# A change to a kernel

A Trainium2 kernel in Tile for eight cores. Each change is traced through the code before it is run; then its result is given, and at the end why.

## The reference

~~~python
import numpy as np
import jax
import jax.numpy as jnp
def _softmax(x, axis=-1):
    return jax.nn.softmax(x, axis=axis)
def _gelu(x):
    return jax.nn.gelu(x, approximate=True)
def _silu(x):
    return jax.nn.silu(x)
def _sigmoid(x):
    return jax.nn.sigmoid(x)
def _layernorm(x, axis=-1, eps=1e-05):
    m = jnp.mean(x, axis=axis, keepdims=True)
    v = jnp.var(x, axis=axis, keepdims=True)
    return (x - m) / jnp.sqrt(v + eps)
def _scatter_add(tgt, idx, src, axis=0):
    return tgt.at[idx].add(src)
def _segment_sum(src, seg, n):
    return jax.ops.segment_sum(src, seg, n)
kernel_name = 'mk_prb_d1_jaxref_r8_14e9fd'
def setup_float32(seed: int=0):
    np.random.seed(seed)
    _w = jnp.asarray
    def _L0_attn_setup():
        import jax, jax.numpy as jnp
        import numpy as np
        B, T = (4, 256)
        D_MODEL = 128
        N_HEADS = 8
        HEAD_DIM = 32
        KV_LRANK = 64
        def _orthogonalize_per_head(w):
            chunks = w.reshape(N_HEADS, HEAD_DIM, D_MODEL)
            def ns(m):
                A = m @ m.T
                Bm = 1.5 * jnp.eye(HEAD_DIM, dtype=m.dtype) - 0.5 * A
                return Bm @ m
            return jax.vmap(ns)(chunks).reshape(w.shape)
        key = jax.random.key(0)
        ks = jax.random.split(key, 6)
        def lin(k, out_dim, in_dim):
            bound = 1.0 / np.sqrt(in_dim)
            return jax.random.uniform(k, (out_dim, in_dim), jnp.float32, -bound, bound)
        Wq = _orthogonalize_per_head(lin(ks[0], N_HEADS * HEAD_DIM, D_MODEL))
        return {'x': jax.random.normal(ks[1], (B, T, D_MODEL), jnp.float32), 'Wq': Wq, 'Wkv_down': lin(ks[2], KV_LRANK, D_MODEL), 'Wk_up': lin(ks[3], N_HEADS * HEAD_DIM, KV_LRANK), 'Wv_up': lin(ks[4], N_HEADS * HEAD_DIM, KV_LRANK), 'Wo': lin(ks[5], D_MODEL, N_HEADS * HEAD_DIM)}
    _L0_attn_in = _L0_attn_setup()
    def _L0_ffn_setup():
        import jax, jax.numpy as jnp
        import numpy as np
        TOP_K = 2
        key = jax.random.key(0)
        ks = jax.random.split(key, 5)
        B, T, D, F, E = (2, 256, 128, 512, 8)
        x = jax.random.normal(ks[0], (B, T, D), dtype=jnp.float32)
        router_w = jax.random.normal(ks[1], (D, E + 1), dtype=jnp.float32) * 0.02
        router_b = jax.random.normal(ks[2], (E + 1,), dtype=jnp.float32) * 0.02
        w1 = jax.random.normal(ks[3], (E, D, F), dtype=jnp.float32) * 0.02
        w2 = jax.random.normal(ks[4], (E, F, D), dtype=jnp.float32) * 0.02
        return {'x': x, 'router_w': router_w, 'router_b': router_b, 'w1': w1, 'w2': w2}
    _L0_ffn_in = _L0_ffn_setup()
    _d = {'L0_attn_x': _L0_attn_in['x'], 'L0_attn_Wq': _L0_attn_in['Wq'], 'L0_attn_Wkv_down': _L0_attn_in['Wkv_down'], 'L0_attn_Wk_up': _L0_attn_in['Wk_up'], 'L0_attn_Wv_up': _L0_attn_in['Wv_up'], 'L0_attn_Wo': _L0_attn_in['Wo'], 'L0_ffn_router_w': _L0_ffn_in['router_w'], 'L0_ffn_router_b': _L0_ffn_in['router_b'], 'L0_ffn_w1': _L0_ffn_in['w1'], 'L0_ffn_w2': _L0_ffn_in['w2']}
    _x0 = _d['L0_attn_x']
    _d['L0_attn_x'] = jax.random.normal(jax.random.fold_in(jax.random.key(0), 1), (4, 1024, 128), dtype=_x0.dtype)
    del _x0
    return _d
def reference_float32(L0_attn_x, L0_attn_Wq, L0_attn_Wkv_down, L0_attn_Wk_up, L0_attn_Wv_up, L0_attn_Wo, L0_ffn_router_w, L0_ffn_router_b, L0_ffn_w1, L0_ffn_w2):
    def _L0_attn_ref(x, Wq, Wkv_down, Wk_up, Wv_up, Wo):
        import jax, jax.numpy as jnp
        import numpy as np
        B, T = (4, 256)
        D_MODEL = 128
        N_HEADS = 8
        HEAD_DIM = 32
        KV_LRANK = 64
        def _orthogonalize_per_head(w):
            chunks = w.reshape(N_HEADS, HEAD_DIM, D_MODEL)
            def ns(m):
                A = m @ m.T
                Bm = 1.5 * jnp.eye(HEAD_DIM, dtype=m.dtype) - 0.5 * A
                return Bm @ m
            return jax.vmap(ns)(chunks).reshape(w.shape)
        b, t, _ = x.shape
        q = (x @ Wq.T).reshape(b, t, N_HEADS, HEAD_DIM)
        kv_latent = x @ Wkv_down.T
        k = (kv_latent @ Wk_up.T).reshape(b, t, N_HEADS, HEAD_DIM)
        v = (kv_latent @ Wv_up.T).reshape(b, t, N_HEADS, HEAD_DIM)
        scale = HEAD_DIM ** (-0.5)
        scores = jnp.einsum('bqhd,bkhd->bhqk', q, k) * scale
        attn = jax.nn.softmax(scores, axis=-1)
        out = jnp.einsum('bhqk,bkhd->bqhd', attn, v)
        out = out.reshape(b, t, N_HEADS * HEAD_DIM)
        return out @ Wo.T
    def _L0_ffn_ref(x, router_w, router_b, w1, w2):
        import jax, jax.numpy as jnp
        import numpy as np
        TOP_K = 2
        E = w1.shape[0]
        logits = x @ router_w + router_b
        probs = jax.nn.softmax(logits, axis=-1)
        top_v, top_i = jax.lax.top_k(probs, TOP_K)
        gates = jnp.sum(jax.nn.one_hot(top_i, E + 1, dtype=x.dtype) * top_v[..., None], axis=-2)
        h = jax.nn.gelu(jnp.einsum('btd,edf->ebtf', x, w1), approximate=False)
        y = jnp.einsum('ebtf,efd->ebtd', h, w2)
        out = jnp.einsum('bte,ebtd->btd', gates[..., :E], y) + gates[..., E:] * x
        return out
    x = L0_attn_x
    xn = _layernorm(x, axis=-1)
    x = x + _L0_attn_ref(xn, L0_attn_Wq, L0_attn_Wkv_down, L0_attn_Wk_up, L0_attn_Wv_up, L0_attn_Wo) + _L0_ffn_ref(xn, L0_ffn_router_w, L0_ffn_router_b, L0_ffn_w1, L0_ffn_w2)
    return x
_drawn_inputs = setup_float32
def setup_float32(seed=0):
    import zlib
    import numpy as np
    out = dict(_drawn_inputs(seed))
    spreads = {}
    factors = {'L0_attn_Wq': 7.567,
     'L0_attn_Wkv_down': 7.632,
     'L0_attn_Wk_up': 7.562,
     'L0_attn_Wv_up': 6.046,
     'L0_attn_Wo': 6.062,
     'L0_ffn_router_b': 36.296,
     'L0_ffn_w1': 45.68,
     'L0_ffn_w2': 41.517,
     'L0_ffn_router_w': 8.0}
    for name, (base, spread) in spreads.items():
        noise = np.random.default_rng([zlib.crc32(name.encode()), seed]).standard_normal(out[name].shape)
        drawn = base * np.exp(spread * noise) if base else spread * noise
        out[name] = jnp.asarray(drawn.astype(out[name].dtype))
    for name, factor in factors.items():
        out[name] = (out[name] * factor).astype(out[name].dtype)
    return out
def setup_inputs():
    return {k: jnp.asarray(v).astype(jnp.bfloat16) for k, v in setup_float32(0).items()}
def reference(**inputs):
    out = reference_float32(**{k: v.astype(jnp.float32) for k, v in inputs.items()})
    return jax.tree.map(lambda v: v.astype(jnp.bfloat16), out)
~~~

## The kernel

This version passes the check below.

~~~python
from contextlib import ExitStack
import heapq
from concourse import mybir
import concourse.bass as bass
from concourse.kernels.custom_comms.operand import get_peer_info
from concourse.libnrt import PhysicalAddress
from concourse.masks import make_identity
from concourse.replica_groups import logical_to_physical_core_id
dt = mybir.dt
AF = mybir.ActivationFunctionType
ALU = mybir.AluOpType
AX = mybir.AxisListType
F32, BF, FH = dt.float32, dt.bfloat16, dt.float16
SCALE = 32 ** -0.5
ENGINES = {mybir.EngineType.PE, mybir.EngineType.Activation, mybir.EngineType.DVE, mybir.EngineType.Pool}
EULER = 2.718281828459045
def input_shard_spec():
    return {"L0_attn_x": (("core_a", "core_b"), "hbm", None)}
class Hold:
    def __init__(self, tag):
        self.tag, self.slot, self.want = tag, None, None
class Task:
    def __init__(self, **kw):
        self.__dict__.update(kw)
        self.end = None
class Sched:
    CROSS, SAME, SWITCH, URGENT, STARVE, BIAS = 0.2, 0.06, 0.105, 0.0, 0.3, 0.8
    def __init__(self, slots):
        self.free = {tag: [0.0] * n for tag, n in slots.items()}
        self.tasks = []
    def hold(self, tag):
        return Hold(tag)
    def add(self, eng, dur, fn, deps=(), prio=50, take=None, give=None, mode=0, after=0.0, feeds=None, half=None, self_arg=False):
        t = Task(eng=eng, dur=dur, fn=fn, deps=list(deps), prio=prio, take=take, give=give, mode=mode,
                 after=after, idx=len(self.tasks), feeds=feeds, half=half, sink=None, self_arg=self_arg)
        for d in t.deps:
            if d.feeds == eng and d.sink is None:
                d.sink = t
        self.tasks.append(t)
        return t
    def slot(self, t, now):
        ok = [i for i, x in enumerate(self.free[t.take.tag]) if x is not None and x <= now and t.take.want in (None, i)]
        return min(ok, key=lambda i: self.free[t.take.tag][i]) if ok else None
    def pick_pe(self, ready, mode, backlog, now):
        crit = [t for t in ready if t.prio < 10 and t.feeds is None]
        if crit:
            return crit[0]
        fill = [t for t in ready if t.feeds is None]
        best = {}
        for t in ready:
            if t.feeds is None or t.feeds in best:
                continue
            if t.half is not None and not (
                    mode == 1 or self.open_half == 1 - t.half or backlog["DVE"] < self.STARVE
                    or sum(x is not None and x <= now for x in self.free[t.take.tag]) > 1):
                continue
            best[t.feeds] = t
        slack = {}
        for f, t in best.items():
            slack[f] = backlog[f] - t.dur - (self.SWITCH if t.mode != mode else 0) - self.CROSS - (self.BIAS if f == "DVE" else 0)
        urgent = [f for f in best if slack[f] < self.URGENT]
        if urgent:
            return best[min(urgent, key=lambda f: slack[f])]
        same = [best[f] for f in ("DVE", "ACT") if f in best and best[f].mode == mode]
        if same:
            return same[0]
        same = [t for t in fill if t.mode == mode]
        if same:
            return same[0]
        if fill:
            return fill[0]
        for f in ("DVE", "ACT"):
            if f in best:
                return best[f]
        return None
    def run(self):
        todo = {}
        for t in self.tasks:
            todo.setdefault(t.eng, []).append(t)
        for q in todo.values():
            q.sort(key=lambda t: (t.prio, t.idx))
        idle = {e: 0.0 for e in todo}
        mode = 0
        now = 0.0
        left = len(self.tasks)
        fed = {"DVE": [], "ACT": []}
        self.open_half = None
        times = sorted({t.after for t in self.tasks})
        while left:
            for e, q in todo.items():
                if idle[e] > now:
                    continue
                ready = []
                for t in q:
                    if t.after > now or any(
                            d.end is None or d.end + (self.SAME if d.eng == e else self.CROSS) > now for d in t.deps):
                        continue
                    if t.take is not None and self.slot(t, now) is None:
                        continue
                    ready.append(t)
                    if e != "PE":
                        break
                if not ready:
                    continue
                t = ready[0]
                if e == "PE":
                    backlog = {}
                    for f in fed:
                        fed[f] = [x for x in fed[f] if x.end is None]
                        backlog[f] = max(0.0, idle[f] - now) + sum(x.dur for x in fed[f])
                    t = self.pick_pe(ready, mode, backlog, now)
                    if t is None:
                        continue
                if t.take is not None:
                    t.take.slot = self.slot(t, now)
                    self.free[t.take.tag][t.take.slot] = None
                dur = t.dur
                if e == "PE":
                    t.lead = 0 if self.open_half is None else 1 - self.open_half
                    if t.mode != 1 or t.mode != mode:
                        self.open_half, t.lead = None, 0
                    if t.half is not None:
                        if self.open_half == 1 - t.half:
                            dur, self.open_half = 0.02, None
                        else:
                            self.open_half = t.half
                    if t.mode != mode:
                        dur += self.SWITCH
                    mode = t.mode
                    if t.sink is not None:
                        fed[t.feeds].append(t.sink)
                t.end = now + dur
                idle[e] = t.end
                for x in (0.0, self.SAME, self.CROSS - 0.05, self.CROSS):
                    heapq.heappush(times, t.end + x)
                if t.give is not None:
                    self.free[t.give.tag][t.give.slot] = t.end + self.CROSS - 0.05
                t.fn(t) if t.self_arg else t.fn()
                q.remove(t)
                left -= 1
            while times and times[0] <= now + 1e-9:
                heapq.heappop(times)
            now = heapq.heappop(times) + 1e-9
def kernel(tc, ins, outs):
    nc = tc.nc
    out = outs[0]
    x = ins["L0_attn_x"]
    PE, ACT, DVE, POOL, SP = nc.tensor, nc.scalar, nc.vector, nc.gpsimd, nc.sync
    with ExitStack() as late, \
         tc.tile_pool(name="sb", bufs=1) as sb, \
         tc.tile_pool(name="pp", bufs=20) as pp, \
         tc.tile_pool(name="ps", bufs=1, space=bass.MemoryType.PSUM) as ps:
        slots = {"S": [ps.tile([128, 512], F32, name=f"S{i}") for i in range(3)],
                 "E": [ps.tile([128, 1024], F32, name=f"E{i}") for i in range(2)]}
        slots["S"].append(ps.tile([128, 512], F32, name="S3"))
        acc = slots["S"][3][:].rearrange("p (n d) -> p n d", n=4)
        def view(tag, i, dtype, width, rows=128):
            n = width // 2 if dtype in (BF, FH) else width
            ap = slots[tag][i][0:rows, 0:n]
            return ap.bitcast(dtype) if dtype in (BF, FH) else ap
        ACT.preload_act_table_set("natural_log_exp_and_others")
        x_own = sb.tile([128, 4, 128], BF, name="x_own")
        SP.dma_start(out=x_own[:], in_=x[0].rearrange("(p n) d -> p n d", p=128))
        x_peer = sb.tile([128, 4, 128], BF, name="x_peer")
        x_all = [x_own[:, n, :] for n in range(4)] + [x_peer[:, n, :] for n in range(4)]
        wku_r = sb.tile([128, 2, 64], BF, name="wku_r")
        SP.dma_start(out=wku_r[:], in_=ins["L0_attn_Wk_up"].rearrange("(j p) d -> p j d", p=128))
        wvu_r = sb.tile([128, 2, 64], BF, name="wvu_r")
        ACT.dma_start(out=wvu_r[:], in_=ins["L0_attn_Wv_up"].rearrange("(j p) d -> p j d", p=128))
        wkd = sb.tile([64, 128], BF, name="wkd")
        ACT.dma_start(out=wkd[:], in_=ins["L0_attn_Wkv_down"][:, :])
        wq_r = sb.tile([128, 2, 128], BF, name="wq_r")
        ACT.dma_start(out=wq_r[:], in_=ins["L0_attn_Wq"].rearrange("(j p) d -> p j d", p=128))
        rw = sb.tile([128, 9], BF, name="rw")
        SP.dma_start(out=rw[:], in_=ins["L0_ffn_router_w"][:, :])
        rb = sb.tile([1, 9], BF, name="rb")
        SP.dma_start(out=rb[:], in_=ins["L0_ffn_router_b"].rearrange("(a e) -> a e", a=1))
        w1 = sb.tile([128, 8, 512], BF, name="w1")
        w1v = ins["L0_ffn_w1"].rearrange("e d f -> d e f")
        for e in range(0, 8, 2):
            SP.dma_start(out=w1[:, e:e + 2, :], in_=w1v[:, e:e + 2])
        wo_r = sb.tile([128, 256], BF, name="wo_r")
        SP.dma_start(out=wo_r[:], in_=ins["L0_attn_Wo"][:, :])
        w2 = sb.tile([128, 8, 4, 128], BF, name="w2")
        w2v = ins["L0_ffn_w2"].rearrange("e (p c) d -> p e c d", c=4)
        SP.dma_start(out=w2[:, 0:4], in_=w2v[:, 0:4])
        SP.dma_start(out=w2[:, 4:8], in_=w2v[:, 4:8])
        with tc.manual_schedule(engines=ENGINES):
            wz = sb.tile([128, 512], BF, name="wz")
            DVE.memset(wz[:], 0.0)
            idb = sb.tile([128, 128], BF, name="idb")
            make_identity(nc, idb[:])
            epsb = sb.tile([128, 1], F32, name="epsb")
            DVE.memset(epsb[:], 1e-5)
            ones = sb.tile([128, 128], BF, name="ones")
            POOL.memset(ones[:], 1.0)
            wqT = sb.tile([128, 2, 128], FH, name="wqT")
            wkT = sb.tile([128, 2, 128], FH, name="wkT")
            idh = sb.tile([128, 128], FH, name="idh")
            POOL.tensor_copy(idh[:], idb[:])
            mask = sb.tile([128, 2], F32, name="mask")
            POOL.memset(mask[:], 0.0)
            kb = sb.tile([128, 2], F32, name="kb")
            POOL.memset(kb[:], 0.0)
            for r in range(4):
                POOL.memset(mask[32 * r:32 * r + 32, r % 2:r % 2 + 1], 1.0)
                POOL.memset(kb[32 * r:32 * r + 1, 1 - r % 2:2 - r % 2], 1.0)
            iot = sb.tile([128, 9], F32, name="iot")
            POOL.iota(iot[:], [[1, 9]], base=0, channel_multiplier=0, allow_small_or_imprecise_dtypes=True)
            mhalf = sb.tile([128, 4], F32, name="mhalf")
            POOL.memset(mhalf[:], -0.5)
            v = sb.tile([128, 8, 8, 33], FH, name="v")
            POOL.memset(v[:, :, :, 32:33], 1.0)
            nm = sb.tile([128, 4, 4, 128], FH, name="nm")
        every = [sb.tile([128, 8, 256], BF, name=f"every{k}") for k in range(2)]
        cc = late.enter_context(tc.collective(replica_groups=[list(range(8))], shared_outs=[x_peer[:], every[0][:], every[1][:]], sems=4))
        for arm in tc.SwitchCoreId([mybir.EngineType.Pool], n=128):
            first = arm.logical - arm.logical % 8
            there = PhysicalAddress.from_phys(logical_to_physical_core_id(first + (arm.logical % 8 ^ 1), arm.node_id_4))
            to, back = get_peer_info(arm.pa, there), get_peer_info(there, arm.pa)
            cc.remote_dma(x_peer[:].rearrange("p n d -> p (n d)"), x_own[:].rearrange("p n d -> p (n d)"), remote_sem=cc.sems[3],
                          pid=to.peer_pid, routing_id=to.peer_routing_id, dma_engine_mask=to.peer_dma_mask)
            cc.wait_inc(cc.sems[3], bin(back.peer_dma_mask).count("1"), acquire=[x_peer[:]])
        with tc.manual_schedule(engines=ENGINES):
            tw = slots["E"][1]
            def warm(k):
                for _ in range(k):
                    PE.matmul(tw[:, 0:512], wz[:, 0:128], wz[:], start=True, stop=True)
            st = sb.tile([128, 8, 6], F32, name="st")
            mv = sb.tile([128, 8, 2], F32, name="mv")
            rstd = sb.tile([128, 8], F32, name="rstd")
            lv = sb.tile([128, 8], F32, name="lv")
            nmr = sb.tile([128, 8], F32, name="nmr")
            xn = sb.tile([128, 8, 128], FH, name="xn")
            xnT = sb.tile([128, 1024], FH, name="xnT")
            xq = xnT[:, 0:512]
            def stats(g):
                for n in range(4 * g, 4 * g + 4):
                    DVE.bn_stats(st[:, n, :], x_all[n])
            def aggr(g):
                for n in range(4 * g, 4 * g + 4):
                    DVE.bn_aggr(mv[:, n, :], st[:, n, :])
            def root(g):
                s_ = slice(4 * g, 4 * g + 4)
                ACT.activation(lv[:, s_], mv[:, s_, 1], AF.Ln, bias=epsb[:])
                ACT.activation(rstd[:, s_], lv[:, s_], AF.Exp, scale=-0.5)
            def xn_dve(n):
                DVE.tensor_scalar(xn[:, n, :], x_all[n], mv[:, n, 0:1], rstd[:, n:n + 1], ALU.subtract, ALU.mult)
            def xn_act(n):
                ACT.activation(xn[:, n, :], x_all[n], AF.Identity, bias=nmr[:, n:n + 1], scale=rstd[:, n:n + 1])
            def mknmr(g):
                s_ = slice(4 * g, 4 * g + 4)
                DVE.scalar_tensor_tensor(nmr[:, s_], mv[:, s_, 0], -1.0, rstd[:, s_], ALU.mult, ALU.mult)
            warm(5)
            stats(0)
            aggr(0)
            t4 = view("S", 1, BF, 512)
            for n in range(2):
                PE.transpose(t4[:, n * 128:(n + 1) * 128], x_all[n], idb[:])
            t1 = view("S", 0, BF, 512, 64)
            for j in range(2):
                PE.transpose(t1[:, j * 128:(j + 1) * 128], wku_r[:, j, :], idb[:])
                PE.transpose(t1[:, 256 + j * 128:256 + (j + 1) * 128], wvu_r[:, j, :], idb[:])
            for n in range(2, 4):
                PE.transpose(t4[:, n * 128:(n + 1) * 128], x_all[n], idb[:])
            warm(1)
            xrT = sb.tile([128, 512], BF, name="xrT")
            wkvT = sb.tile([64, 512], BF, name="wkvT")
            DVE.tensor_copy(wkvT[:], t1)
            root(0)
            ACT.preload_act_table(AF.Gelu)
            t2 = view("S", 2, F32, 512)
            PE.matmul(t2, wkd[:], wkvT[:], start=True, stop=True)
            t0 = view("E", 0, BF, 256)
            t3 = [view("S", 3, FH, 256), view("E", 1, FH, 256)]
            wvT = sb.tile([128, 256], FH, name="wvT")
            lg = sb.tile([128, 6, 9], F32, name="lg")
            for n in range(3):
                xn_dve(n)
            POOL.tensor_scalar(xn[:, 3, :], x_all[3], mv[:, 3, 0:1], rstd[:, 3:4], ALU.subtract, ALU.mult)
            def t3_tp(k):
                for n in range(2 * k, 2 * k + 2):
                    PE.transpose(t3[k][:, n % 2 * 128:(n % 2 + 1) * 128], xn[:, n, :], idh[:])
            t3_tp(0)
            for j in range(2):
                PE.transpose(t0[:, j * 128:(j + 1) * 128], wq_r[:, j, :], idb[:])
            t3_tp(1)
            ACT.copy(wkT[:].rearrange("d g w -> d (g w)"), t2[:, 0:256])
            DVE.tensor_copy(xrT[:], t4)
            for k in range(2):
                DVE.tensor_copy(xnT[:, k * 256:(k + 1) * 256], t3[k])
            ACT.activation(wqT[:].rearrange("d g w -> d (g w)"), t0, AF.Copy, scale=SCALE)
            t5 = view("S", 0, F32, 96).rearrange("p (a b) -> p a b", a=6)
            for n in range(4):
                PE.matmul(t5[:, n, 0:9], xrT[:, n * 128:(n + 1) * 128], rw[:], start=True, stop=True)
            PE.matmul(t5[:, 4, 0:9], ones[:], rw[:], start=True, stop=True)
            PE.matmul(t5[:, 5, 0:9], ones[0:1, :], rb[:], start=True, stop=True)
            DVE.tensor_copy(lg[:], t5[:, :, 0:9])
            ACT.copy(wvT[:], t2[:, 256:512])
            sched = Sched({"S": 4, "E": 2})
            acc_hold = sched.hold("S")
            acc_hold.want = 3
            add = sched.add
            b49 = [128, 4, 9]
            lo, l1, l2, l3, u, ex, g1, g2, g, th_, den, num = [
                sb.tile(b49, F32, name=q) for q in ("lo", "l1", "l2", "l3", "u", "ex", "g1", "g2", "g", "th_", "den", "num")]
            m8 = sb.tile([128, 4, 8], F32, name="m8")
            i8 = sb.tile([128, 4, 8], dt.uint32, name="i8")
            i8f = sb.tile([128, 4, 2], F32, name="i8f")
            zs = sb.tile([128, 4], F32, name="zs")
            gb = sb.tile([128, 4, 8], BF, name="gb")
            gT = sb.tile([8, 512], BF, name="gT")
            G = sb.tile([128, 8, 512], BF, name="G")
            hT = sb.tile([128, 8, 4, 512], BF, name="hT")
            mx = sb.tile([128, 4, 2, 4, 2], F32, name="mx")
            woT = sb.tile([128, 2, 128], FH, name="woT")
            qall = sb.tile([128, 4, 512], FH, name="qall")
            qT = [qall[:, p, :] for p in range(4)]
            qA = [sb.tile([128, 512], FH, name=f"qA{p}") for p in range(4)]
            kT = [sb.tile([128, 1024], FH, name=f"kT{p}") for p in range(4)]
            gdram = nc.dram_tensor("gdram", [8, 512], BF)
            def f():
                POOL.tensor_tensor(l1[:], lg[:, 4:5, :].to_broadcast(b49), mv[:, 0:4, 0:1].to_broadcast(b49), ALU.mult)
                POOL.tensor_tensor(l2[:], lg[:, 0:4, :], l1[:], ALU.subtract)
                POOL.tensor_tensor(l3[:], l2[:], rstd[:, 0:4].unsqueeze(2).to_broadcast(b49), ALU.mult)
                POOL.tensor_tensor(lo[:], l3[:], lg[:, 5:6, :].to_broadcast(b49), ALU.add)
            r_lo = add("Pool", 0.8, f, prio=0)
            def f():
                for n in range(4):
                    DVE.max(m8[:, n, :], lo[:, n, :])
            r_mx = add("DVE", 0.31, f, [r_lo], prio=1)
            r_u = add("Pool", 0.3, lambda: POOL.tensor_tensor(u[:], lo[:], m8[:, :, 0:1].to_broadcast(b49), ALU.subtract), [r_mx], prio=0)
            r_th = add("ACT", 0.2, lambda: ACT.activation(th_[:], u[:], AF.Tanh, scale=0.5), [r_u], prio=0)
            def f():
                POOL.tensor_scalar(den[:], th_[:], -1.0, 1.0, ALU.mult, ALU.add)
                POOL.tensor_scalar(num[:], th_[:], 1.0, None, ALU.add)
            r_dn = add("Pool", 0.5, f, [r_th], prio=0)
            r_rc = add("DVE", 0.3, lambda: DVE.reciprocal(den[:], den[:]), [r_dn], prio=1)
            r_ex = add("Pool", 0.3, lambda: POOL.tensor_tensor(ex[:], num[:], den[:], ALU.mult), [r_rc], prio=0)
            def f():
                for n in range(4):
                    DVE.max_index(i8[:, n, :], m8[:, n, :], lo[:, n, :])
                DVE.tensor_copy(i8f[:], i8[:, :, 0:2])
            r_mi = add("DVE", 0.4, f, [r_mx], prio=2)
            def f():
                ib = iot[:].unsqueeze(1).to_broadcast(b49)
                DVE.tensor_tensor(g1[:], ib, i8f[:, :, 0:1].to_broadcast(b49), ALU.is_equal)
                DVE.tensor_tensor(g2[:], ib, i8f[:, :, 1:2].to_broadcast(b49), ALU.is_equal)
            r_eq = add("DVE", 0.22, f, [r_mi], prio=2)
            def f():
                DVE.tensor_reduce(zs[:], ex[:], AX.X, ALU.add)
                DVE.reciprocal(zs[:], zs[:])
            r_zs = add("DVE", 0.26, f, [r_ex], prio=1)
            def f():
                POOL.tensor_tensor(g1[:], g1[:], g2[:], ALU.add)
                POOL.tensor_tensor(g1[:], ex[:], g1[:], ALU.mult)
                POOL.tensor_tensor(g[:], g1[:], zs[:].unsqueeze(2).to_broadcast(b49), ALU.mult)
                POOL.tensor_copy(gb[:], g[:, :, 0:8])
            r_g = add("Pool", 1.1, f, [r_eq, r_zs], prio=0)
            nmset = add("Pool", 1.75, lambda: POOL.memset(nm[:], 0.0), [r_g], prio=3)
            h = sched.hold("S")
            def f(h=h):
                for n in range(4):
                    PE.transpose(view("S", h.slot, BF, 512, 8)[:, n * 128:(n + 1) * 128], gb[:, n, :], idb[:])
            r_gt = add("PE", 0.3, f, [r_g], prio=1, take=h)
            def f(h=h):
                DVE.tensor_copy(gT[:], view("S", h.slot, BF, 512, 8))
                SP.dma_start(out=gdram[:, :], in_=gT[:])
                for e in range(0, 8, 2):
                    SP.dma_start(out=G[:, e:e + 2, :], in_=gdram[e:e + 2, :].flatten().rearrange("(a n) -> a n", a=1).to_broadcast([128, 1024]).rearrange("p (e t) -> p e t", e=2))
            r_gv = add("DVE", 0.33, f, [r_gt], prio=1, give=h)
            Gd = [add(f"DMA{i}", 4.4 + 0.8 * i, lambda: None, [r_gv]) for i in range(4)]
            def f():
                for n in range(4, 8):
                    DVE.bn_stats(st[:, n, :], x_all[n])
            o_st = add("DVE", 0.82, f, prio=4)
            o_ag = add("DVE", 0.3, lambda: aggr(1), [o_st], prio=4)
            def f():
                POOL.tensor_scalar(lv[:, 4:8], mv[:, 4:8, 1], 1e-5, None, ALU.add)
                POOL.tensor_tensor(rstd[:, 4:8], lv[:, 4:8], mhalf[:], ALU.pow)
            o_rs = add("Pool", 1.3, f, [o_ag], prio=1)
            o_xn = [add("DVE", 0.23, lambda n=n: xn_dve(n), [o_rs], prio=5) for n in range(4, 8)]
            h = sched.hold("S")
            def f(h=h):
                for n in range(4):
                    PE.transpose(view("S", h.slot, FH, 512)[:, n * 128:(n + 1) * 128], xn[:, 4 + n, :], idh[:])
            o_tp = add("PE", 0.3, f, o_xn, prio=2, take=h)
            o_xT = add("DVE", 0.33, lambda h=h: DVE.tensor_copy(xnT[:, 512:1024], view("S", h.slot, FH, 512)), [o_tp], prio=3, give=h)
            def mm_k(out, p, c):
                PE.matmul(out, wkT[:, p, :], xnT[:, c * 512:(c + 1) * 512], start=True, stop=True)
            def mm_q(out, p):
                PE.matmul(out, wqT[:, p, :], xq, start=True, stop=True)
            def k_out(p, sl, src):
                ACT.activation(kT[p][:, sl], src, AF.Identity, bias=kb[:, p % 2:p % 2 + 1], scale=mask[:, p % 2:p % 2 + 1])
            def proj_v(gr, deps, prio):
                h = sched.hold("E")
                def f():
                    for n in range(4):
                        PE.matmul(slots["E"][h.slot][:, n * 256:(n + 1) * 256], xnT[:, (4 * gr + n) * 128:(4 * gr + n + 1) * 128], wvT[:], start=True, stop=True)
                a = add("PE", 0.526, f, deps, prio=prio, take=h, feeds="ACT")
                return add("ACT", 0.91, lambda: ACT.copy(v[:, 4 * gr:4 * gr + 4, :, 0:32], slots["E"][h.slot][:].rearrange("k (n h w) -> k n h w", n=4, w=32)),
                           [a], prio=prio, give=h)
            q_ok, k_ok = {}, {}
            h = sched.hold("S")
            a = add("PE", 0.263, lambda h=h: mm_k(view("S", h.slot, F32, 512), 0, 0), [], prio=0, take=h)
            k_ok[0, 0] = add("ACT", 0.66, lambda h=h: k_out(0, slice(0, 512), view("S", h.slot, F32, 512)), [a], prio=0)
            k10 = add("ACT", 0.66, lambda h=h: k_out(1, slice(0, 512), view("S", h.slot, F32, 512)), [k_ok[0, 0]], prio=4, give=h)
            h = sched.hold("S")
            a = add("PE", 0.263, lambda h=h: mm_q(view("S", h.slot, F32, 512), 0), [], prio=1, take=h)
            q_ok[0] = add("DVE", 0.6, lambda h=h: DVE.tensor_scalar(qT[0], view("S", h.slot, F32, 512), mask[:, 0:1], None, ALU.mult), [a], prio=0)
            q_ok[1] = add("DVE", 0.6, lambda h=h: DVE.tensor_scalar(qT[1], view("S", h.slot, F32, 512), mask[:, 1:2], None, ALU.mult), [q_ok[0]], prio=4, give=h)
            LANE = 100.0
            h = sched.hold("E")
            a = add("PE", 0.263, lambda h=h: mm_k(slots["E"][h.slot][:, 0:512], 0, 1), [o_xT], prio=3, take=h, feeds="ACT")
            k_ok[0, 1] = add("ACT", 0.66, lambda h=h: k_out(0, slice(512, 1024), slots["E"][h.slot][:, 0:512]), [a], prio=3)
            k_ok[1, 0] = k_ok[1, 1] = add("ACT", 0.66, lambda h=h: k_out(1, slice(512, 1024), slots["E"][h.slot][:, 0:512]), [k_ok[0, 1], k10], prio=4, give=h)
            h = sched.hold("E")
            a = add("PE", 0.263, lambda h=h: mm_q(slots["E"][h.slot][:, 0:512], 1), [], prio=LANE + 9.5, take=h, feeds="ACT")
            for p in (2, 3):
                a = q_ok[p] = add("ACT", 0.48, lambda p=p, h=h: ACT.activation(qT[p], slots["E"][h.slot][:, 0:512], AF.Copy, scale=mask[:, p % 2:p % 2 + 1]),
                                  [a], prio=LANE + 9.5, give=h if p == 3 else None)
            h = sched.hold("E")
            def f(h=h):
                for c in range(2):
                    mm_k(slots["E"][h.slot][:, c * 512:(c + 1) * 512], 1, c)
            a = add("PE", 0.526, f, [o_xT], prio=LANE + 11.7, take=h, feeds="ACT")
            for p in (2, 3):
                a = k_ok[p, 0] = k_ok[p, 1] = add("ACT", 1.09, lambda p=p, h=h: k_out(p, slice(0, 1024), slots["E"][h.slot][:]), [a], prio=LANE + 11.7, give=h if p == 3 else None)
            v_ok = [proj_v(gr, [o_xT], LANE + 13 + gr - 0.2) for gr in range(2)]
            gate_ok = {}
            g_last = None
            for i in range(16):
                e, c2 = divmod(i, 2)
                h = sched.hold("E")
                def f(e=e, c2=c2, h=h):
                    for j in range(2):
                        PE.matmul(slots["E"][h.slot][:, j * 512:(j + 1) * 512],
                                  w1[:, e, :].rearrange("d (p c) -> d c p", c=4)[:, 2 * c2 + j, :], xq, start=True, stop=True)
                a = add("PE", 0.526, f, [], prio=LANE + i, take=h, feeds="ACT")
                g_last = add("ACT", 0.904, lambda e=e, c2=c2, h=h: ACT.activation(
                    hT[:, e, 2 * c2:2 * c2 + 2, :], slots["E"][h.slot][:].rearrange("p (c t) -> p c t", c=2), AF.Gelu), [a], prio=LANE + i, give=h)
                def f(e=e, c2=c2):
                    POOL.tensor_tensor(hT[:, e, 2 * c2:2 * c2 + 2, :], hT[:, e, 2 * c2:2 * c2 + 2, :],
                                       G[:, e, :].unsqueeze(1).to_broadcast([128, 2, 512]), ALU.mult)
                gate_ok[i] = add("Pool", 2.12, f, [g_last, Gd[e // 2]], prio=10 + i)
            first = [True]
            acc0 = []
            into = [[], []]
            def acc_mm(n, lhsT, rhs):
                PE.matmul(acc[:, n, :], lhsT, rhs, start=first[0], stop=False, skip_group_check=True)
                first[0] = False
            def acc_add(k, dur, f, deps, prio):
                a = add("PE", dur, f, deps + acc0, prio=prio if acc0 else 2, take=None if acc0 else acc_hold)
                if not acc0:
                    acc0.append(a)
                into[k].append(a)
            def ffn2(k, deps):
                for i in range(32):
                    e, c = divmod(i, 4)
                    def f(e=e, c=c):
                        for n in (2 * k, 2 * k + 1):
                            acc_mm(n, hT[:, e, c, n * 128:(n + 1) * 128], w2[:, e, c, :])
                    acc_add(k, 0.132, f, [gate_ok[2 * e + c // 2]] + deps, 5000 + 100 * k + i)
            ffn2(0, [])
            h = sched.hold("E")
            def f(h=h):
                for j in range(2):
                    PE.transpose(view("E", h.slot, BF, 256)[:, j * 128:(j + 1) * 128], wo_r[:, 128 * j:128 * j + 128], idb[:])
            w_t = add("PE", 0.15, f, [], prio=LANE + 15.5, take=h, feeds="ACT")
            w_ok = add("ACT", 0.3, lambda h=h: ACT.copy(woT[:].rearrange("a p d -> a (p d)"), view("E", h.slot, BF, 256)), [w_t], prio=LANE + 15.5, give=h)
            groups = [(p, tuple(range(4))) for p in range(2)] + [(p, ns) for ns in ((0, 1), (2, 3)) for p in (2, 3)]
            at = [sb.tile([128, 4, 2, 2, 32], FH, name=f"at{gr}") for gr in range(2)]
            n1 = [[] for _ in range(4)]
            wo_late = []
            sidx = 0
            xi = 0
            for p, ns in groups:
                w = 128 * len(ns)
                lo_t = 128 * ns[0]
                tag = f"{p}_{ns[0]}"
                reds = []
                order = [(n, c) for c in range(2) for n in ns] if p == 0 else [(n, c) for n in ns for c in range(2)]
                for n, c in order:
                    for hd in range(2):
                        h = sched.hold("S")
                        def f(p=p, n=n, c=c, hd=hd, h=h):
                            PE.matmul(view("S", h.slot, F32, 512), qT[p][64 * hd:64 * hd + 64, n * 128:(n + 1) * 128],
                                      kT[p][64 * hd:64 * hd + 64, c * 512:(c + 1) * 512], start=True, stop=True)
                        a = add("PE", 0.263, f, [q_ok[p], k_ok[p, c]], prio=10 + 0.01 * sidx, take=h, mode=1, feeds="DVE", half=hd)
                        def f(p=p, n=n, c=c, hd=hd, h=h):
                            DVE.tensor_reduce(mx[:, p, c, n, hd:hd + 1], view("S", h.slot, F32, 512), AX.X, ALU.max, negate=True)
                        reds.append(add("DVE", 0.598, f, [a], prio=10 + 0.01 * sidx, give=h))
                        sidx += 1
                def f(p=p, ns=ns):
                    s_ = slice(ns[0], ns[-1] + 1)
                    DVE.tensor_tensor(nm[:, p].rearrange("q n (a b) -> q n a b", a=2)[:, s_, :, 32 * (1 - p % 2)], mx[:, p, 0, s_], mx[:, p, 1, s_], ALU.min)
                fa = add("DVE", 0.08, f, reds + [nmset], prio=0)
                h = sched.hold("S")
                def f(p=p, ns=ns, h=h, w=w):
                    for j, n in enumerate(ns):
                        PE.transpose(view("S", h.slot, FH, w)[:, j * 128:(j + 1) * 128], nm[:, p, n, :], idh[:])
                fb = add("PE", 0.07 * len(ns), f, [fa], prio=0, take=h)
                def f(p=p, h=h, w=w, lo_t=lo_t):
                    DVE.tensor_tensor(qA[p][:, lo_t:lo_t + w], view("S", h.slot, FH, w), qT[p][:, lo_t:lo_t + w], ALU.add)
                fc = add("DVE", 0.09 + 0.06 * len(ns), f, [fb], prio=0, give=h)
                kpu = 4 // len(ns)
                xs, Ps = [], []
                for kt in range(0, 8, kpu):
                    h = sched.hold("E")
                    def f(t, p=p, kt=kt, h=h, kpu=kpu, lo_t=lo_t, w=w):
                        for j in range(kpu):
                            for hd in (t.lead, 1 - t.lead):
                                PE.matmul(slots["E"][h.slot][:, hd * 512 + j * w:hd * 512 + (j + 1) * w],
                                          kT[p][64 * hd:64 * hd + 64, (kt + j) * 128:(kt + j + 1) * 128],
                                          qA[p][64 * hd:64 * hd + 64, lo_t:lo_t + w], start=True, stop=True)
                    a = add("PE", 0.283, f, [fc, k_ok[p, 1]], prio=LANE + 20 + xi, take=h, mode=1, feeds="ACT", self_arg=True)
                    cell = {}
                    def f(h=h, kpu=kpu, w=w, cell=cell):
                        cell["P"] = pp.tile([128, 2, 512], BF, name="P")
                        ACT.activation(cell["P"][:], slots["E"][h.slot][:].rearrange("k (h t) -> k h t", h=2), AF.Exp)
                    x_ = add("ACT", 0.904 + (1.3 if xi == 0 else 0), f, [a, g_last], prio=LANE + 20 + xi, give=h)
                    xs.append(x_)
                    Ps.append(cell)
                    xi += 1
                hv = sched.hold("S")
                prev = None
                nu = len(xs)
                for i in range(nu):
                    def f(p=p, i=i, kpu=kpu, ns=ns, hv=hv, Ps=Ps, nu=nu, w=w):
                        av = view("S", hv.slot, F32, len(ns) * 66).rearrange("q (n h w) -> q n h w", n=len(ns), h=2)
                        P = Ps[i]["P"]
                        for j in range(kpu):
                            for m in range(len(ns)):
                                for hd in range(2):
                                    PE.matmul(av[:, m, hd, :], P[:, hd, j * w + m * 128:j * w + (m + 1) * 128], v[:, i * kpu + j, 4 * (p // 2) + p % 2 + 2 * hd, :],
                                              start=(i == 0 and j == 0 and m == 0 and hd == 0), stop=(i == nu - 1 and j == kpu - 1), skip_group_check=True)
                    deps = [xs[i], v_ok[0], v_ok[1]]
                    if i == 0:
                        deps.append(xs[nu - 3])
                    else:
                        deps.append(prev)
                    prev = add("PE", 0.2, f, deps, prio=5 if i == 0 else 50, take=hv if i == 0 else None)
                R = sb.tile([128, len(ns), 2], F32, name=f"R{tag}")
                def f(p=p, ns=ns, hv=hv, R=R):
                    av = view("S", hv.slot, F32, len(ns) * 66).rearrange("q (n h w) -> q n h w", n=len(ns), h=2)
                    DVE.reciprocal(R[:], av[:, :, :, 32])
                    DVE.tensor_tensor(at[p // 2][:, ns[0]:ns[-1] + 1, :, p % 2], av[:, :, :, 0:32], R[:].unsqueeze(3).to_broadcast([128, len(ns), 2, 32]), ALU.mult)
                n1[p].append(add("DVE", 0.25 + 0.075 * len(ns), f, [prev], prio=3, give=hv))
                if p % 2 == 0:
                    continue
                gr = p // 2
                aT = sb.tile([128, w], FH, name=f"aT{tag}")
                h = sched.hold("S")
                def f(ns=ns, h=h, w=w, gr=gr):
                    for j, n in enumerate(ns):
                        PE.transpose(view("S", h.slot, FH, w)[:, j * 128:(j + 1) * 128], at[gr][:, n].rearrange("q p h w -> q (p h w)"), idh[:])
                n2 = add("PE", 0.07 * len(ns), f, n1[p - 1][-1:] + n1[p][-1:], prio=4, take=h)
                if p == 1:
                    n3 = add("ACT", 0.48, lambda h=h, w=w, aT=aT: ACT.copy(aT[:], view("S", h.slot, FH, w)), [n2], prio=3, give=h)
                else:
                    n3 = add("DVE", 0.2, lambda h=h, w=w, aT=aT: DVE.tensor_copy(aT[:], view("S", h.slot, FH, w)), [n2], prio=2, give=h)
                for k in range(2):
                    if 2 * k not in ns:
                        continue
                    def f(k=k, gr=gr, ns=ns, aT=aT):
                        for n in (2 * k, 2 * k + 1):
                            j = n - ns[0]
                            acc_mm(n, aT[:, j * 128:(j + 1) * 128], woT[:, gr, :])
                    wo_late.append((k, f, [n3, w_ok], p))
            ffn2(1, [])
            for k, f, deps, p in wo_late:
                acc_add(k, 0.14, f, deps, 4 if p == 3 else 60)
            base = sb.tile([128, 4, 128], F32, name="base")
            def f():
                POOL.tensor_tensor(base[:], xn[:, 0:4], g[:, :, 8:9].to_broadcast([128, 4, 128]), ALU.mult)
                POOL.tensor_tensor(base[:], base[:], x_own[:], ALU.add)
            based = add("Pool", 2.2, f, [r_g], prio=9)
            parts = [(0, slice(0, 128)), (1, slice(0, 64)), (1, slice(64, 128))]
            res = [sb.tile([128, 256], BF, name=f"res{k}") for k in range(2)]
            for k in range(2):
                def f(k=k):
                    DVE.tensor_tensor(res[k][:].rearrange("p (n d) -> p n d", n=2), acc[:, 2 * k:2 * k + 2], base[:, 2 * k:2 * k + 2], ALU.add)
                r_ = add("DVE", 0.33, f, into[k] + [based], prio=1)
                for i, (kk, sl) in enumerate(parts):
                    if kk == k:
                        add("Pool", 0.1, lambda k=k, i=i, sl=sl: cc.remote_dma_broadcast_einops(every[k][sl], res[k][sl], remote_sem=cc.sems[i], repeat="R p f -> S p R f"), [r_], prio=2000 + i)
            sched.run()
            for i, (k, sl) in enumerate(parts):
                cc.wait_inc(cc.sems[i], 16, acquire=[every[k][sl]])
        late.close()
        ov = out.rearrange("b (h p k n) d -> k p (b h) (n d)", h=2, p=128, k=2, n=2)
        for k, sl in parts:
            SP.dma_start(out=ov[k][sl], in_=every[k][sl])
~~~

## The check

Each version is built for the chip and then run in the instruction-level simulator with its race detector on. The run must end, and the outputs must be finite and agree with the reference within bounds. A version can fail by a data race, a semaphore race, a deadlock, NaN or inf, wrong values, a read of memory that it has not written, or a refusal by the build. The simulator fills memory that was never written with NaN and refuses most reads of bytes that still belong to an earlier tile. Tile gives a tile its slot at its first write; tiles of one tag take their slots in the order in which the code first writes them, while other ready work may be reordered; a deadlock over slots is found when the kernel is built.

## Change 1, to the kernel above

~~~diff
--- before.py
+++ after.py
@@ -209,8 +209,7 @@
             POOL.iota(iot[:], [[1, 9]], base=0, channel_multiplier=0, allow_small_or_imprecise_dtypes=True)
             mhalf = sb.tile([128, 4], F32, name="mhalf")
             POOL.memset(mhalf[:], -0.5)
-            v = sb.tile([128, 8, 8, 33], FH, name="v")
-            POOL.memset(v[:, :, :, 32:33], 1.0)
+            v = sb.tile([128, 8, 8, 32], FH, name="v")
             nm = sb.tile([128, 4, 4, 128], FH, name="nm")
         every = [sb.tile([128, 8, 256], BF, name=f"every{k}") for k in range(2)]
         cc = late.enter_context(tc.collective(replica_groups=[list(range(8))], shared_outs=[x_peer[:], every[0][:], every[1][:]], sems=4))
@@ -398,7 +397,7 @@
                     for n in range(4):
                         PE.matmul(slots["E"][h.slot][:, n * 256:(n + 1) * 256], xnT[:, (4 * gr + n) * 128:(4 * gr + n + 1) * 128], wvT[:], start=True, stop=True)
                 a = add("PE", 0.526, f, deps, prio=prio, take=h, feeds="ACT")
-                return add("ACT", 0.91, lambda: ACT.copy(v[:, 4 * gr:4 * gr + 4, :, 0:32], slots["E"][h.slot][:].rearrange("k (n h w) -> k n h w", n=4, w=32)),
+                return add("ACT", 0.91, lambda: ACT.copy(v[:, 4 * gr:4 * gr + 4], slots["E"][h.slot][:].rearrange("k (n h w) -> k n h w", n=4, w=32)),
                            [a], prio=prio, give=h)
             q_ok, k_ok = {}, {}
             h = sched.hold("S")
@@ -469,7 +468,7 @@
             w_t = add("PE", 0.15, f, [], prio=LANE + 15.5, take=h, feeds="ACT")
             w_ok = add("ACT", 0.3, lambda h=h: ACT.copy(woT[:].rearrange("a p d -> a (p d)"), view("E", h.slot, BF, 256)), [w_t], prio=LANE + 15.5, give=h)
             groups = [(p, tuple(range(4))) for p in range(2)] + [(p, ns) for ns in ((0, 1), (2, 3)) for p in (2, 3)]
-            at = [sb.tile([128, 4, 2, 2, 32], FH, name=f"at{gr}") for gr in range(2)]
+            aTs = {}
             n1 = [[] for _ in range(4)]
             wo_late = []
             sidx = 0
@@ -525,40 +524,34 @@
                 hv = sched.hold("S")
                 prev = None
                 nu = len(xs)
+                own, oth = 64 * (p % 2), 64 * (1 - p % 2)
                 for i in range(nu):
-                    def f(p=p, i=i, kpu=kpu, ns=ns, hv=hv, Ps=Ps, nu=nu, w=w):
-                        av = view("S", hv.slot, F32, len(ns) * 66).rearrange("q (n h w) -> q n h w", n=len(ns), h=2)
+                    def f(p=p, i=i, kpu=kpu, hv=hv, Ps=Ps, nu=nu, w=w, own=own, oth=oth):
+                        av = view("S", hv.slot, F32, w)
                         P = Ps[i]["P"]
                         for j in range(kpu):
-                            for m in range(len(ns)):
-                                for hd in range(2):
-                                    PE.matmul(av[:, m, hd, :], P[:, hd, j * w + m * 128:j * w + (m + 1) * 128], v[:, i * kpu + j, 4 * (p // 2) + p % 2 + 2 * hd, :],
-                                              start=(i == 0 and j == 0 and m == 0 and hd == 0), stop=(i == nu - 1 and j == kpu - 1), skip_group_check=True)
+                            for r, hd, lhsT in [(own, 0, None), (own + 32, 1, None), (oth, 0, ones[:, 0:32]), (oth + 32, 1, ones[:, 0:32])]:
+                                PE.matmul(av[r:r + 32, :], v[:, i * kpu + j, 4 * (p // 2) + p % 2 + 2 * hd, :] if lhsT is None else lhsT,
+                                          P[:, hd, j * w:(j + 1) * w], start=(i == 0 and j == 0), stop=(i == nu - 1 and j == kpu - 1), skip_group_check=True)
                     deps = [xs[i], v_ok[0], v_ok[1]]
                     if i == 0:
                         deps.append(xs[nu - 3])
                     else:
                         deps.append(prev)
-                    prev = add("PE", 0.2, f, deps, prio=5 if i == 0 else 50, take=hv if i == 0 else None)
-                R = sb.tile([128, len(ns), 2], F32, name=f"R{tag}")
-                def f(p=p, ns=ns, hv=hv, R=R):
-                    av = view("S", hv.slot, F32, len(ns) * 66).rearrange("q (n h w) -> q n h w", n=len(ns), h=2)
-                    DVE.reciprocal(R[:], av[:, :, :, 32])
-                    DVE.tensor_tensor(at[p // 2][:, ns[0]:ns[-1] + 1, :, p % 2], av[:, :, :, 0:32], R[:].unsqueeze(3).to_broadcast([128, len(ns), 2, 32]), ALU.mult)
-                n1[p].append(add("DVE", 0.25 + 0.075 * len(ns), f, [prev], prio=3, give=hv))
+                    prev = add("PE", 0.24, f, deps, prio=5 if i == 0 else 50, take=hv if i == 0 else None, mode=2)
+                gr = p // 2
+                if p % 2 == 0:
+                    aTs[gr, lo_t] = sb.tile([128, w], FH, name=f"aT{tag}")
+                aT = aTs[gr, lo_t]
+                R = sb.tile([128, w], F32, name=f"R{tag}")
+                def f(hv=hv, R=R, aT=aT, w=w, own=own, oth=oth):
+                    av = view("S", hv.slot, F32, w)
+                    DVE.reciprocal(R[own:own + 64, :], av[oth:oth + 64, :])
+                    DVE.tensor_tensor(aT[own:own + 64, :], av[own:own + 64, :], R[own:own + 64, :], ALU.mult)
+                n1[p].append(add("DVE", 0.13 + w / 426, f, [prev], prio=3, give=hv))
                 if p % 2 == 0:
                     continue
-                gr = p // 2
-                aT = sb.tile([128, w], FH, name=f"aT{tag}")
-                h = sched.hold("S")
-                def f(ns=ns, h=h, w=w, gr=gr):
-                    for j, n in enumerate(ns):
-                        PE.transpose(view("S", h.slot, FH, w)[:, j * 128:(j + 1) * 128], at[gr][:, n].rearrange("q p h w -> q (p h w)"), idh[:])
-                n2 = add("PE", 0.07 * len(ns), f, n1[p - 1][-1:] + n1[p][-1:], prio=4, take=h)
-                if p == 1:
-                    n3 = add("ACT", 0.48, lambda h=h, w=w, aT=aT: ACT.copy(aT[:], view("S", h.slot, FH, w)), [n2], prio=3, give=h)
-                else:
-                    n3 = add("DVE", 0.2, lambda h=h, w=w, aT=aT: DVE.tensor_copy(aT[:], view("S", h.slot, FH, w)), [n2], prio=2, give=h)
+                n3s = [n1[p - 1][-1], n1[p][-1]]
                 for k in range(2):
                     if 2 * k not in ns:
                         continue
@@ -566,7 +559,7 @@
                         for n in (2 * k, 2 * k + 1):
                             j = n - ns[0]
                             acc_mm(n, aT[:, j * 128:(j + 1) * 128], woT[:, gr, :])
-                    wo_late.append((k, f, [n3, w_ok], p))
+                    wo_late.append((k, f, n3s + [w_ok], p))
             ffn2(1, [])
             for k, f, deps, p in wo_late:
                 acc_add(k, 0.14, f, deps, 4 if p == 3 else 60)
~~~

### Trace

1. The diff, hunk by hunk.
 - `v` shrinks from `[128, 8, 8, 33]` to `[128, 8, 8, 32]`; the memset of the ones column goes.
 - `proj_v` copies into `v[:, 4*gr:4*gr+4]` instead of `[..., 0:32]`.
 - The two `at` tiles go; a dict `aTs` appears.
 - The PV product is turned round: `v` or `ones[:, 0:32]` is stationary, `P` is moving, and the output is `av[r:r+32, :]` in an S bank. `mode=2` and duration 0.24 are new.
 - Normalisation becomes a reciprocal `av[oth]` to `R[own]`, then a multiply into `aT[own]`. `R` becomes `[128, w]`.
 - The `at` transpose and the evacuation to `aT` go, and `n3` becomes `n3s`.
 - `wo_late` depends on `n3s + [w_ok]`.

2. `v` first. E holds 1024 fp32 as (n 4, h 8, w 32). The destination `v[:, 4*gr:4*gr+4]` is `[128, 4, 8, 32]`. The shapes agree, and gr 0 and 1 together write all eight key tiles. Column 32 is no longer read anywhere, because `R` now comes from rows `oth`. Nothing unwritten is read here.

3. Matmul legality. For p=0, w=512: `lhsT` is `v[:, kt, head, :]`, K=128 and M=32; `rhs` is `P[:, hd, j*512:(j+1)*512]` with kpu=1, so j=0 and N=512. The output is 32 partitions by 512 fp32, exactly one bank of an S slot. For p=2 with ns=(0,1): w=256, kpu=2, and j=0,1 cover `P` columns 0:256 and 256:512, matching the score writer's `hd*512 + j*w`. Output starts are 0, 32, 64 and 96, which the Trainium skill's matmul page gives as the column-tile starts. The fp16 `v` with bf16 `P` is the pairing the old product already multiplied, with the operands exchanged. `ones` is `[128, 128]` bf16, written by the Pool memset in the first block.

4. Do four groups open in one bank clear one another? Each uses `start=(i == 0 and j == 0)`. The Trainium skill's PSUM page states that on trn2 the clear covers the bank times the quadrants that the matmul writes. The four outputs occupy four different quadrants, so each clears only its own bits. The first trip overwrites all four; middle trips such as i=4, j=0 add; the last is i=nu-1, j=kpu-1. The sums are complete and initialised.

5. Coverage of rows. For p=0: own=0, oth=64. Rows 0:32 take hd 0, 32:64 take hd 1, 64:96 the denominators of hd 0, and 96:128 those of hd 1. The reciprocal maps 64:128 onto `R[0:64]`, so row 32 meets hd 1's sum. For p=1, own=64 and oth=0; the mapping mirrors. `ones` has 32 columns, so each sum is repeated over its 32 rows. Numerator and denominator match.

6. Vector operands. The reciprocal has one PSUM input and an SBUF output starting in another 64-row half. The multiply reads one PSUM tensor and one SBUF tensor, all starting at `own`. At most one input is in PSUM, as the PSUM page requires, and there are never two SBUF inputs in different quadrants. Both instructions sit in one function; Tile orders the `R` write before its read.

7. Scheduling. p=0 creates `aTs[0, 0]`; p=1 finds it. For gr=1 the order is (2, lo 0), (3, lo 0), (2, lo 256), (3, lo 256), so every odd p finds its key and `n1[p-1][-1]` is the matching half. `n3s` therefore waits for both halves of `aT`. The bank is released with `give=hv` after the multiply. In `Sched`, `mode=2` only adds SWITCH and resets `open_half`, since `t.mode != 1`. No edge forms a cycle. The removed `n2` and `n3` took an S slot each, so slot pressure falls.

8. Space: six `R` tiles now take 2×2048 + 4×1024 = 8192 bytes per partition, while `at` gives back 2048 and `v` 128. Large tiles such as `hT` (32 KiB) and 20 `P` tiles (40 KiB) leave the pool far below about 208 KiB, so the growth of some 6 KiB is small.

9. Does the row order of `aT` still agree with `woT`? The old `at` was `[128, 4, 2, 2, 32]`, written at `at[p // 2][:, ns..., :, p % 2]` with hd in dimension 2. Its flattening gave row 64*hd + 32*(p%2) + d. The new row is 64*(p%2) + 32*hd + d. These differ whenever hd and p%2 differ.

10. Which head sits where? Masks set `mask[32r:32r+32, r%2]`, and scores contract rows `64*hd:64*hd+64`, so pair (p, hd) is head 2*hd + p%2 within the group. The PV line agrees: `v[..., 4 * (p // 2) + p % 2 + 2 * hd, :]`. For gr=0:
 - p=0, hd=0: head 0, new rows 0:32.
 - p=0, hd=1: head 2, new rows 32:64.
 - p=1, hd=0: head 1, new rows 64:96.
 - p=1, hd=1: head 3, new rows 96:128.
So `aT` holds heads 0, 2, 1, 3.

11. Is `woT` permuted to match? It is built by `PE.transpose(..., wo_r[:, 128 * j:128 * j + 128], idb[:])` and a straight `ACT.copy`. `wo_r` is a plain load of `L0_attn_Wo`. Row i of `woT[:, g, :]` is thus Wo's column 128g + i: heads 0, 1, 2, 3. No hunk touches these lines, nor the projections that fix the head order.

12. Consequence. `acc_mm(n, aT[:, ...], woT[:, gr, :])` contracts row by row. Rows 32:64 pair head 2's output with head 1's Wo columns, and rows 64:96 pair head 1 with head 2's. The same happens in gr=1 with heads 5 and 6. Four of eight heads go through wrong weights on every token and every core. The weights are random per head and Wv_up and Wo are scaled by about 6, so the attention term is not negligible beside x. Everything stays finite, since the sums are positive.

13. Weighing. Legality, accumulation, slots, dependencies and space close. The head permutation is certain on every schedule and alters the output without any refusal, race or NaN. The forecast is that the run ends with finite outputs that disagree with the reference.

Verdict before the run: it gives wrong values (chance of passing: 4 in 100).

### Result

The version gave wrong values.

~~~text
AssertionError: relative error 5.747240e-01 > 2e-2
assert 0.574724013655025 < 0.02
~~~

## Trying a fix

Steps 9 to 12 found this fault. The relative error 5.747240e-01 against the bound 2e-2 is the finite mismatch they forecast: `aT` has heads 0, 2, 1, 3 per group, `woT` 0, 1, 2, 3. Loading `wo_r` in `aT` order repairs it and keeps the wide normalisation.

~~~diff
--- before.py
+++ after.py
@@ -181,5 +181,9 @@
             SP.dma_start(out=w1[:, e:e + 2, :], in_=w1v[:, e:e + 2])
         wo_r = sb.tile([128, 256], BF, name="wo_r")
-        SP.dma_start(out=wo_r[:], in_=ins["L0_attn_Wo"][:, :])
+        wo_to = wo_r[:].rearrange("o (g a b w) -> o g a b w", g=2, a=2, b=2)
+        wo_of = ins["L0_attn_Wo"].rearrange("o (g b a w) -> o g a b w", g=2, b=2, a=2)
+        for a in range(2):
+            for b in range(2):
+                SP.dma_start(out=wo_to[:, :, a, b, :], in_=wo_of[:, :, a, b, :])
         w2 = sb.tile([128, 8, 4, 128], BF, name="w2")
         w2v = ins["L0_ffn_w2"].rearrange("e (p c) d -> p e c d", c=4)
~~~

Row 64a + 32b + d of each `woT` group now holds Wo column 64b + 32a + d, which is head 2b + a, the head that `aT` has there with a = p%2 and b = hd. Four loads of 128 by 2 by 32 elements cover all 256 columns once. The new risks are three more DMAs with short 64-byte runs and a second numeric fault hidden by the first. Neither is visible in the code, so a pass is likely. Chance of passing: 90 in 100.

The patched version passed the check.

The run confirms that loading Wo in the row order of `aT` cures the fault; the new PV product and normalisation stay. It does not show how a chip behaves (not run there). The patch gives up the single load of `wo_r` for four with 64-byte runs. Permuting the `wo_r` columns at the `PE.transpose`, with a separate transpose for each block of 32 columns, would be another place. The forecast's "Neither is visible in the code" is false of the DMAs: the patch itself shows four in place of one.

## Why change 1 failed

The rule that decides the case is that a contraction pairs equal rows of its two operands, which comes from the code and from the Trainium skill's matmul page (`lhsT.T @ rhs`). Before the change the deleted `at` tile protected the pairing: `"q p h w -> q (p h w)"` flattened it with hd outside `p % 2`, so each group stood in Wo's own column order. A chip would compute the same wrong product (not run).

The trace in hindsight. The forecast was right, and steps 9 to 11 decided it. Step 7 has two false statements. "`mode=2` only adds SWITCH and resets `open_half`": `pick_pe` also compares `t.mode` when it chooses among ready work, and mode 0 already reset `open_half`. "The removed `n2` and `n3` took an S slot each": they shared one hold `h`, taken by `n2` and given back by `n3`. Step 5's "`ones` has 32 columns" is false as well: the tile is `[128, 128]`, as step 3 says, and it is the slice `ones[:, 0:32]` that has 32 columns. None of the three bears on the fault. The patched version keeps the new PV product and passed, which bears out, for this check, what steps 3 to 8 conclude on legality, accumulation, order and space.

To carry over. When a change builds an operand of a contraction in another way, recompute what each of its rows holds (here, which head) and compare it, row by row, with the other operand.
